# A change to a kernel

A Trainium2 kernel in raw Bass for eight cores. Each change is traced through the code before it is run; then its result is given, and at the end why.

## The inputs

From the reference program:

~~~python
kernel_name = 'mk_xattn_ffn_d2_seqx_r8_8f30dc'
~~~

The reference program's inputs, by name, type and shape, before any split over the cores:

~~~text
x: float32 [8, 128, 512]
ctx_4096: float32 [8, 128, 512]
mask_Bx1x4096_ff1: float32 [8, 1, 512]
mask_1x1xSxS2_ff0: float32 [1, 1, 128, 128]
L0_xattn_Wq: float32 [64, 128]
L0_xattn_bq: float32 [64]
L0_xattn_Wk: float32 [64, 128]
L0_xattn_bk: float32 [64]
L0_xattn_Wv: float32 [64, 128]
L0_xattn_bv: float32 [64]
L0_xattn_Wo: float32 [128, 64]
L0_xattn_bo: float32 [128]
L0_ffn_w_gate: float32 [1376, 512]
L0_ffn_w_up: float32 [1376, 512]
L0_ffn_w_down: float32 [512, 1376]
L1_xattn_Wq: float32 [4096, 512]
L1_xattn_Wk: float32 [1024, 512]
L1_xattn_Wv: float32 [1024, 512]
L1_xattn_Wo: float32 [512, 4096]
L1_xattn_q_norm_w: float32 [128]
L1_xattn_k_norm_w: float32 [128]
L1_ffn_w12: float32 [1024, 512]
L1_ffn_b12: float32 [1024]
L1_ffn_w3: float32 [512, 512]
L1_ffn_b3: float32 [512]
~~~

## The kernel

This version passes the check below. Parts that the changes do not touch are left out, as marked.

~~~python
from contextlib import ExitStack
import concourse.bass as bass
from concourse import mybir
F32 = mybir.dt.float32
FR = mybir.dt.float32r
ACT = mybir.ActivationFunctionType
ALU = mybir.AluOpType
AX_X = mybir.AxisListType.X
CORES = 8
P = 128
D = 512
KC = D // P
EPS = 1e-5
H0, DH0 = 8, 8
E0 = H0 * DH0
STACK = 32
NPATCH = D // P
MASKED = -1e30
KVH, GROUP, HD = 8, 4, 128
# ... lines 20 to 22 left out
STREAM = (["k0", "k1", "v0", "g0", "u0", "g1", "u1", "d0", "g2", "u2", "d1", "d2", "v1", "q0", "q1"]
# ... lines 24 to 26 left out
WHOLE = ("k0", "k1", "v0", "v1")
# ... lines 28 to 34 left out
DOWN = ["d0", "d1", "d2"]
GATE = ["g0", "g1", "g2"]
UP = ["u0", "u1", "u2"]
# ... lines 38 to 44 stand in the diff
def build(nc, A, out):
    with ExitStack() as ctx:
        def alloc(stack):
            return lambda name, shape, dt=F32: stack.enter_context(nc.sbuf_tensor(name, shape, dt))
        ps = ctx.enter_context(nc.psum_tensor("ps", [P, 8, 512], F32))
        g_ = alloc(ctx)
        stage = g_("stage", [P, STAGES, KC, D])
        x = g_("x", [P, D])
        xn = g_("xn", [P, D])
        hT = g_("hT", [P, KC, P])
        ctxT = g_("ctxT", [P, KC, P])
        ident = g_("ident", [P, P])
        neghalf = g_("neghalf", [P, KVH])
        stats = g_("stats", [P, 2, 6])
# ... lines 59 to 64 stand in the diff
        v = g_("v", [P, KVH, HD])
        ksum = g_("ksum", [P, KVH])
        kvar = g_("kvar", [P, KVH])
        krstd = g_("krstd", [P, KVH])
        norm_w = g_("norm_w", [P, 3])
        ones = g_("ones", [1, P])
        ones_r = g_("ones_r", [1, P], FR)
        with ExitStack() as l0:
            a_ = alloc(l0)
            ctx_nat = a_("ctx_nat", [P, D])
            wst = a_("wst", [P, 4, P])
            stack_col = a_("stack_col", [P, 6])
            q_sel = a_("q_sel", [P, 1])
# ... lines 78 to 100 stand in the diff
            mask1 = a_("mask1", [P, P])
            bias_in = a_("bias_in", [1, 3 * D])
            bias_hi = a_("bias_hi", [1, 3 * D], FR)
            bias_lo = a_("bias_lo", [1, 3 * D], FR)
            silu = a_("silu", [P, 2, D])
            gated = a_("gated", [P, 2, D])
            gT = a_("gT", [P, 2, KC, P])
            q_sq = a_("q_sq", [P, GROUP, HD])
            q_norm = a_("q_norm", [P, 2, GROUP, HD])
            qT = a_("qT", [P, 2, GROUP, P])
            qsum = a_("qsum", [P, GROUP])
            qvar = a_("qvar", [P, GROUP])
            rq = a_("rq", [P, GROUP])
            prob = a_("prob", [P, 2, GROUP, P])
            negmax = a_("negmax", [P, 2, GROUP])
            den = a_("den", [P, 2, GROUP])
            rden = a_("rden", [P, 2, GROUP])
            pT = a_("pT", [P, 2, GROUP, P])
            oT = a_("oT", [P, 2, GROUP, P])
# ... lines 120 to 130 stand in the diff
            s_done masked_ready negmax_ready exp_ready rden_ready pn_ready p_turned pT_ready
            pv_done oT_ready
# ... lines 133 to 148 stand in the diff
            return ps[:, bank:bank + 2, :].rearrange("p a (s n) -> p a s n", n=P)
        def heads(bank, n=GROUP):
            return ps[:, bank].rearrange("p (h d) -> p h d", h=n)
# ... lines 152 to 154 left out
            eng.wait_ge(w_in[slot_of(name)], 16 * (AT[name] // STAGES + 1))
        block = ctx.enter_context(nc.Block())
        @block.sync
# ... lines 158 to 168 stand in the diff
                if c >= STAGES:
                    sp.wait_ge(S["chunk_used"], c - STAGES + 1)
                n, w = PARTS.get(name, KC), WIDTH.get(name, D)
                sp.dma_start(stage[:, slot_of(name), 0:n, :w], A["weights"][c, :, 0:n, :w])\
# ... lines 173 to 175 left out
            for c in range(STAGES, len(STREAM)):
                if STREAM[c] == "q0":
                    sp.wait_ge(S["half0_ready"], 2)
                    sp.dma_start(mask1[:], A["mask1"]).then_inc(S["att_in"], 16)
                    sp.dma_start(bias_in[:], A["bias"]).then_inc(S["att_in"], 16)
                chunk_load(c)
            sp.wait_ge(S["x_ready"], 3)
            sp.dma_start(out, x[:]).then_inc(S["out_written"], 16)
            sp.wait_ge(S["out_written"], 16)
        @block.gpsimd
# ... lines 186 to 219 stand in the diff
            pool.wait_ge(S["kvar_ready"], 1)
            V.tensor_tensor(krstd[:], kvar[:], neghalf[:], ALU.pow).then_inc(S["krstd_ready"], 1)
# ... lines 222 to 228 stand in the diff
                    V.tensor_tensor(rq[:], qvar[:], neghalf[:, 0:GROUP], ALU.pow).then_inc(S["rq_ready"], 1)
                if 1 <= s <= KVH:
                    g = s - 1
                    pool.wait_ge(S["rden_ready"], g + 1)
                    V.tensor_tensor(prob[:, g % 2], prob[:, g % 2],
                                    rden[:, g % 2].unsqueeze(2).broadcast_to([P, GROUP, P]), ALU.mult)\
                     .then_inc(S["pn_ready"], 1)
                if s in BIAS_STEPS:
                    i = BIAS_STEPS.index(s)
                    cols = slice(i * D, (i + 1) * D)
                    pool.wait_ge(S["bias_hi_ready"], i + 1)
                    V.tensor_tensor(bias_lo[:, cols], bias_in[:, cols], bias_hi[:, cols].bitcast(F32), ALU.subtract)\
                     .then_inc(S["bias_lo_ready"], 1)
            ln_power(3)
        @block.scalar
# ... lines 244 to 262 stand in the diff
                copy(dst, heads(KV_BANKS[i])).then_inc(S[("k_copied", "v_copied")[i // 2]], 1)
            def exp0(u):
                act.wait_ge(S["st0_done"], u + 1)
                nc.scalar.activation(pT0[:, u], tiles(ST_BANKS[u]), ACT.Exp, scale=float(DH0) ** -0.5)\
# ... lines 267 to 296 stand in the diff
                    act.wait_ge(S["chunk_used"], used(DOWN[n - 2]))
                m = parts if rows == P else parts - 1
                last = copy(gT[:, n % 2, 0:m], heads(GT_BANK)[:, 0:m])
                if rows < P:
                    last.then_inc(S["gT_ready"], 1)
                    last = copy(gT[:rows, n % 2, m], heads(GT_BANK)[:rows, m])
                last.then_inc(S["gT_ready"], 1)
# ... lines 304 to 311 left out
            for n in range(2):
                act.wait_ge(S["kT_done"], n + 1)
                nc.scalar.activation(kT[:, 4 * n:4 * n + 4], heads(KT_BANKS[n]), ACT.Copy, scale=norm_w[:, 2:3])\
# ... lines 315 to 317 left out
            for s in range(STEPS):
                if 1 <= s <= KVH:
# ... lines 320 to 322 left out
                    copy(qT[:, g % 2], heads(QT_BANK)).then_inc(S["qT_ready"], 1)
                if s < KVH:
                    act.wait_ge(S["chunk_used"], used(f"q{s}"))
                    wait(act, S["qsum_ready"], s)
                    nc.scalar.activation(q_sq[:], heads(s % 2), ACT.Square).then_inc(S["sq_ready"], 1)
                if s in BIAS_STEPS:
                    i = BIAS_STEPS.index(s)
                    cols = slice(i * D, (i + 1) * D)
                    act.wait_ge(S["att_in"], 32)
                    copy(bias_hi[:, cols], bias_in[:, cols]).then_inc(S["bias_hi_ready"], 1)
                    if s == BIAS_STEPS[-1]:
                        copy(ones_r[:], ones[:]).then_inc(S["bias_hi_ready"], 1)
                if 1 <= s <= KVH:
                    act.wait_ge(S["negmax_ready"], g + 1)
                    for h in range(GROUP):
                        e = nc.scalar.activation(prob[:, g % 2, h], prob[:, g % 2, h], ACT.Exp,
                                                 bias=negmax[:, g % 2, h:h + 1], accum_out=den[:, g % 2, h:h + 1])
                    e.then_inc(S["exp_ready"], 1)
                if 2 <= s <= KVH + 1:
# ... lines 342 to 345 left out
                    copy(oT[:, g % 2], heads(OT_BANK)).then_inc(S["oT_ready"], 1)
            ln_evac(3)
            for j in range(2):
                act.wait_ge(*((S["half_done"], 1) if j == 0 else (S["chunk_used"], used("G"))))
                nc.scalar.activation(silu[:, j, :HALF], ps[:, j, :HALF], ACT.Silu).then_inc(S["silu_ready"], 1)
                act.wait_ge(S["g_turned"], NBLK + j + 1)
                copy(gT[:, 0, 2 * j:2 * j + 2], heads(G1T_BANKS[j])[:, 0:2]).then_inc(S["gT_ready"], 1)
# ... lines 353 to 384 stand in the diff
                                stack_col[:, 0:4:2].unsqueeze(2).broadcast_to([P, 2, 2 * P]), ALU.add)\
                 .then_inc(S["k_stack_ready"], 1)
            def max0(u):
                q, half = divmod(u, 2)
# ... lines 389 to 412 stand in the diff
            V.tensor_tensor(v_aug[:, :, :, 0:DH0],
                            ps[:, V0_BANK, 0:NPATCH * E0].rearrange("p (s h e) -> p s h e", s=NPATCH, h=H0),
                            bv0[:].rearrange("p (h e) -> p h e", e=DH0).unsqueeze(1).broadcast_to([P, NPATCH, H0, DH0]),
                            ALU.add).then_inc(S["v0_ready"], 1)
# ... lines 417 to 429 stand in the diff
            mask_gel(1)
            add0(1)
            def gate_up(n, bank, w=D):
# ... lines 433 to 444 stand in the diff
            dve.wait_ge(S["ksum_ready"], 1)
            V.tensor_scalar(kvar[:], ksum[:], 1.0 / HD, EPS, ALU.mult, ALU.add).then_inc(S["kvar_ready"], 1)
# ... lines 447 to 454 stand in the diff
                    dve.wait_ge(S["p_turned"], g + 1)
                    wait(dve, S["pv_done"], g - 1)
                    V.tensor_copy(pT[:, g % 2], heads(PT_BANK)).then_inc(S["pT_ready"], 1)
                if s < KVH:
                    dve.wait_ge(S["sq_ready"], s + 1)
# ... lines 460 to 466 stand in the diff
                    wait(dve, S["p_turned"], g - 1)
                    V.tensor_tensor(prob[:, g % 2], heads(S_BANK), mask1[:].unsqueeze(1).broadcast_to([P, GROUP, P]),
                                    ALU.add).then_inc(S["masked_ready"], 1)
                    dve.wait_ge(S["masked_ready"], g + 1)
                    V.tensor_reduce(negmax[:, g % 2], prob[:, g % 2], AX_X, ALU.max, negate=True)\
                     .then_inc(S["negmax_ready"], 1)
                if s < KVH:
                    dve.wait_ge(S["rq_ready"], s + 1)
                    wait(dve, S["q_turned"], s - 1)
                    V.tensor_tensor(q_norm[:, s % 2], heads(s % 2), rq[:].unsqueeze(2).broadcast_to([P, GROUP, HD]),
                                    ALU.mult).then_inc(S["qnorm_ready"], 1)
                if 1 <= s <= KVH:
# ... lines 479 to 485 stand in the diff
                V.tensor_tensor(gated[:, j, :HALF], ps[:, 2 + j, :HALF], silu[:, j, :HALF], ALU.mult)\
                 .then_inc(S["gated_ready"], 1)
            add_to_x(DOWN_BANK, "D")
        @block.tensor
        def _(pe):
            T = nc.tensor
            def part(name, p, o, src, start, stop, cols=None):
                chunk_in(pe, name)
                w, rows = WIDTH.get(name, D), src.shape[0]
                cols = cols or slice(0, w)
                last = T.matmul(o, src, stage[:rows, slot_of(name), p, cols], start=start, stop=stop)
                if p == PARTS.get(name, KC) - 1 and cols.stop == w:
                    last.then_inc(S["chunk_used"], 1)
                return last
            def kv(name, p):
                i = WHOLE.index(name)
                if p == 0:
# ... lines 503 to 511 stand in the diff
                if p == KC - 1:
                    last.then_inc(S["chunk_used"], 1)
            def turn(bank, src, n=KC, w=P):
                for k in range(n):
                    last = T.transpose(heads(bank)[:, k], src(k), ident[:])
# ... lines 517 to 524 stand in the diff
                                start=True, stop=True)
# ... lines 526 to 549 stand in the diff
                        cols = slice(patch * P, patch * P + P)
                        qs, ks = q_stack[rows, grp, cols], k_stack[rows, grp, cols]
                        last = T.matmul(tiles(bank)[:, a, s], ks if turned else qs, qs if turned else ks,
# ... lines 553 to 641 stand in the diff
                if n:
                    pe.wait_ge(S["gT_ready"], turned_parts(n - 1))
                for k in range(-(-w // P)):
                    cols = min(P, w - k * P)
                    last = T.transpose(heads(GT_BANK)[:cols, k], gated[:, n % 2, k * P:k * P + cols], ident[:])
                last.then_inc(S["g_turned"], 1)
            def down(n, start, stop, w=D):
                pe.wait_ge(S["gT_ready"], turned_parts(n))
                parts = -(-w // P)
                for k in range(parts):
                    rows = min(P, w - k * P)
# ... lines 653 to 660 stand in the diff
            pe.wait_ge(S["v_copied"], 1)
            turn_gated(0)
# ... lines 663 to 670 left out
            for n in range(2):
                turn(KT_BANKS[n], lambda h: k_norm[:, 4 * n + h]).then_inc(S["kT_done"], 1)
            down(2, False, True, LASTW)
            for p in range(3):
                kv("v1", p)
# ... lines 676 to 682 stand in the diff
                        part(f"o{s - 3}", h, ps[:, WO_BANK], oT[:, (s - 3) % 2, h],
                             s == 3 and h == 0, s == STEPS - 1 and h == GROUP - 1)
                if s < KVH:
                    project(f"q{s}", s % 2, range(KC if s == 1 else 2))
                if 1 <= s <= KVH:
# ... lines 688 to 690 left out
                    turn(QT_BANK, lambda h: q_norm[:, g % 2, h]).then_inc(S["q_turned"], 1)
                if s < KVH and s != 1:
                    project(f"q{s}", s % 2, range(2, KC))
                if 2 <= s <= KVH + 1:
# ... lines 695 to 697 left out
                    turn(PT_BANK, lambda h: prob[:, g % 2, h]).then_inc(S["p_turned"], 1)
                if s == STEPS - 1:
                    pe.wait_ge(S["bias_hi_ready"], 4)
                    pe.wait_ge(S["bias_lo_ready"], 3)
                    for bank, cols in ((0, slice(0, HALF)), (1, slice(HALF, D)), (2, slice(D, D + HALF)),
                                       (3, slice(D + HALF, 2 * D)), (DOWN_BANK, slice(2 * D, 3 * D))):
                        o = ps[:, bank, :cols.stop - cols.start]
                        T.matmul(o, ones_r[:], bias_hi[:, cols], start=True, stop=False)
                        T.matmul(o, ones_r[:], bias_lo[:, cols], start=False, stop=False)
# ... lines 707 to 710 left out
                if 1 <= s <= KVH:
# ... lines 712 to 714 left out
                    for h in range(GROUP):
                        last = T.matmul(heads(S_BANK)[:, h], qT[:, g % 2, h], kT[:, g], start=True, stop=True)
                    last.then_inc(S["s_done"], 1)
                if 3 <= s <= KVH:
                    output(range(2))
                if 2 <= s <= KVH + 1:
# ... lines 721 to 725 left out
                    T.matmul(ps[:, OT_BANK], v[:, g], pT[:, g % 2].rearrange("p h n -> p (h n)"), start=True, stop=True)\
                     .then_inc(S["pv_done"], 1)
# ... lines 728 to 736 stand in the diff
                    last.then_inc(S["half_done"], 1)
            def half_turn(j):
                pe.wait_ge(S["gated_ready"], NBLK + j + 1)
                for k in range(2):
                    last = T.transpose(heads(G1T_BANKS[j])[:, k], gated[:, j, k * P:(k + 1) * P], ident[:])
                last.then_inc(S["g_turned"], 1)
            def half_down(j):
                pe.wait_ge(S["gT_ready"], turned_parts(NBLK - 1) + j + 1)
                for k in range(2 * j, 2 * j + 2):
                    part("D", k, ps[:, DOWN_BANK], gT[:, 0, k], False, k == KC - 1)
# ... lines 747 to 754 left out
def kernel(**inputs):
# ... lines 756 to 759 left out
    def stack(w, group, parts):
        o = np.zeros((P,) + w.shape[1:], w.dtype)
        for h in range(4):
            for r in range(parts):
                at = STACK * h + DH0 * r
                o[at:at + DH0] = w[(4 * group + h) * DH0:(4 * group + h + 1) * DH0]
        return o
    wst = np.zeros((P, 4, P), np.float32)
    stack_col = np.zeros((P, 6), np.float32)
    mask_sel = np.zeros((1, P), np.float32)
    for grp in range(2):
# ... lines 771 to 779 left out
    wo0 = np.zeros((P, 2, P), np.float32)
# ... lines 781 to 816 left out
    for b in range(CORES):
        ctx = a["ctx_4096"][b]
# ... lines 819 to 826 left out
    A = {n[3:]: nc.dram_tensor(n, v.shape, mybir.dt.from_np(v.dtype), kind="ExternalInput").ap()
# ... lines 828 to 832 left out
~~~

## The check

Each version is built for the chip and then run in the instruction-level simulator with its race detector on. The run must end, and the outputs must be finite and agree with the reference within bounds. A version can fail by a data race, a semaphore race, a deadlock, NaN or inf, wrong values, a read of memory that it has not written, or a refusal by the build. The simulator fills memory that was never written with NaN and refuses most reads of bytes that still belong to an earlier tile.

## Change 1, to the kernel above

~~~diff
--- before.py
+++ after.py
@@ -38,7 +38,7 @@
 HALF = D // 2
 BIAS_STEPS = (3, 4, 5)
 STEPS = KVH + 3
-FILL = 12
+FILL = 16
 def wait(eng, sem, value):
     if value > 0:
         eng.wait_ge(sem, value)
@@ -59,6 +59,7 @@
         meanvar = g_("meanvar", [P, 2])
         vareps = g_("vareps", [P, 1])
         rstd = g_("rstd", [P, 1])
+        q_eps = g_("q_eps", [P, 1])
         k_raw = g_("k_raw", [P, KVH, HD])
         k_norm = g_("k_norm", [P, KVH, HD])
         kT = g_("kT", [P, KVH, P])
@@ -78,23 +79,25 @@
             q_bias = a_("q_bias", [P, 2])
             wv0 = a_("wv0", [P, E0])
             bv0 = a_("bv0", [P, E0])
-            sel_rows = a_("sel_rows", [2, P + 1])
+            sel_f32 = a_("sel_f32", [2, STACK * 4])
+            sel_rows = a_("sel_rows", [2, STACK * 4], FR)
             mask_row = a_("mask_row", [1, D])
             mask_step = a_("mask_step", [1, D])
-            key_rows = a_("key_rows", [2, D])
+            key_ones = a_("key_ones", [2, D])
+            key_rows = a_("key_rows", [2, D], FR)
             q_stack = a_("q_stack", [P, 2, D])
             k_stack = a_("k_stack", [P, 2, D])
-            v_aug = a_("v_aug", [P, NPATCH, H0, DH0 + 1])
+            v_aug = a_("v_aug", [P, NPATCH, H0, STACK])
             neg_pad = a_("neg_pad", [P, 2, 4, P])
             pT0 = a_("pT0", [P, 4, 2, 4, P])
-            rden0 = a_("rden0", [P, NPATCH, H0])
+            o_raw = a_("o_raw", [P, 2, 4, P])
+            rden0 = a_("rden0", [P, 2, 4 * GROUP])
             o_tile = a_("o_tile", [P, NPATCH, E0])
             gel = a_("gel", [P, 2, P])
             gel_masked = a_("gel_masked", [P, 2, P])
             wo0 = a_("wo0", [P, 2, P])
-            bo0 = a_("bo0", [P, 1])
+            bo_row = a_("bo_row", [1, P])
             mask_g = a_("mask_g", [P, 2, P])
-            mask_b = a_("mask_b", [P, D])
             zeros = a_("zeros", [P, D], mybir.dt.bfloat16)
         with ExitStack() as l1:
             a_ = alloc(l1)
@@ -120,11 +123,11 @@
         names = """x_in wst_in early_in ctxT_in ctx_in value_in late_in att_in out_written
             ident_zero ident_ready const_ready zeros_ready
             chunk_used
-            ln_step ln_rstd xn_ready ln_turned hT_ready
-            sel_zero key_zero wst_ready q_sel_ready q_bias_ready mask_step_ready mask_ready factor_ready
-            k_stack_done q_stack_done k_stack_ready q_stack_ready v0_done v0_ready vaug_ready neg_zero
-            s0_done max0_ready max_done max_ready st0_done exp0_ready pv0_done rden0_ready o0_ready
-            oT0_done gelu_ready gel_ready wo0_done bo_ready xb_ready half0_ready stats_ready x_ready
+            stats_ready mean_ready var_ready ln_rstd xn_ready ln_turned hT_ready q_eps_ready
+            sel_zero sel_built sel_ready ones_built key_ready wst_ready q_sel_ready q_bias_ready mask_step_ready
+            mask_ready factor_ready k_stack_done q_stack_done k_stack_ready q_stack_ready q_max_ready
+            v0_done v0_ready vaug_zero vaug_ready neg_zero s0_done max0_ready max_turned st0_done exp0_ready pv0_done
+            o_raw_ready o_raw_turned rden0_ready o0_ready oT0_done gelu_ready gel_ready wo0_done half0_ready x_ready
             k_copied v_copied ksq_ready ksum_ready kvar_ready krstd_ready knorm_ready kT_done kT_copied
             half_done silu_ready gated_ready g_turned gT_ready
             sq_ready qsum_ready qvar_ready rq_ready qnorm_ready q_turned qT_ready
@@ -133,16 +136,17 @@
             bias_hi_ready bias_lo_ready""".split()
         S = {n: ctx.enter_context(nc.semaphore(n)) for n in names}
         w_in = [ctx.enter_context(nc.semaphore(f"w_in{i}")) for i in range(STAGES)]
-        K0_BANK, Q0_BANK = 4, 6
-        ST_BANKS = 4, 0, 2, 4
-        V0_BANK, PV0_BANK, WO0_BANKS, OT0_BANKS = 3, 6, (1, 4), (2, 3)
-        KV_BANKS = 0, 5, 6, 6
-        LN_BANK, GT_BANK, DOWN_BANK = 4, 6, 7
+        K0_BANK, Q0_BANK, V0_BANK = 4, 6, 3
+        S_BANKS = 0, 2, 4, 2
+        MAX_BANKS = 0, 2
+        ST_BANKS = 0, 4, 2, 0
+        PV0_BANKS, TURN0_BANKS = (4, 2), (5, 3)
+        KV_BANKS = 6, 7, 6, 6
+        LN_BANKS = 4, 5
+        GT_BANK, DOWN_BANK = 6, 7
         KT_BANKS = 4, 5
         G1T_BANKS = 6, 4
         QT_BANK, S_BANK, PT_BANK, OT_BANK, WO_BANK = 2, 3, 4, 5, 6
-        def pv0(q):
-            return ps[:, PV0_BANK + q, 0:2 * H0 * (DH0 + 1)].rearrange("p (a h e) -> p a h e", a=2, h=H0)
         def pair_cols(q):
             return slice(2 * P * q, 2 * P * (q + 1))
         def tiles(bank):
@@ -158,11 +162,11 @@
         def _(sp):
             sp.dma_start(x[:], A["x"]).then_inc(S["x_in"], 16)
             sp.dma_start(wst[:], A["wst"]).then_inc(S["wst_in"], 16)
-            sp.dma_start(stack_col[:], A["stack_col"]).then_inc(S["early_in"], 16)
-            sp.dma_start(mask_row[:], A["mask"]).then_inc(S["early_in"], 16)
-            sp.wait_ge(S["sel_zero"], 1)
-            sp.dma_start(sel_rows[0:1, 0:P], A["mask_sel"]).then_inc(S["early_in"], 16)
-            sp.dma_start(sel_rows[1:2, 1:P + 1], A["mask_sel"]).then_inc(S["early_in"], 16)
+            sp.dma_start(ctx_nat[:], A["ctx"]).then_inc(S["ctx_in"], 16)
+            sp.dma_start(wv0[:], A["wv0"]).then_inc(S["ctx_in"], 16)
+            sp.dma_start(bv0[:], A["bv0"].partition_broadcast(P)).then_inc(S["value_in"], 16)
+            sp.dma_start(norm_w[:, 0:2], A["norm_w"]).then_inc(S["late_in"], 16)
+            sp.dma_start(bo_row[:], A["bo0"].rearrange("d o -> o d")).then_inc(S["late_in"], 16)
             sp.dma_start(ctxT[:], A["ctxT"]).then_inc(S["ctxT_in"], 16)
             def chunk_load(c):
                 name = STREAM[c]
@@ -186,34 +190,31 @@
         def _(pool):
             V = nc.gpsimd
             V.memset(neghalf[:], -0.5).then_inc(S["const_ready"], 1)
-            V.memset(sel_rows[:], 0.0).then_inc(S["sel_zero"], 1)
             V.memset(zeros[:], 0.0).then_inc(S["zeros_ready"], 1)
+            V.memset(key_ones[:], 1.0).then_inc(S["ones_built"], 1)
+            V.memset(sel_f32[:], 0.0).then_inc(S["sel_zero"], 1)
             V.memset(ident[:], 0.0).then_inc(S["ident_zero"], 1)
             V.memset(ones[:], 1.0).then_inc(S["const_ready"], 1)
-            V.memset(v_aug[:], 1.0).then_inc(S["vaug_ready"], 1)
+            V.memset(v_aug[:], 0.0).then_inc(S["vaug_zero"], 1)
+            pool.wait_ge(S["sel_zero"], 1)
+            V.affine_select(out=sel_f32[:].rearrange("p (h c) -> p h c", c=STACK),
+                            in_=sel_f32[:].rearrange("p (h c) -> p h c", c=STACK),
+                            compare_op=ALU.not_equal, fill=1.0, base=-3 * DH0,
+                            pattern=[[0, 4], [1, STACK]], channel_multiplier=-1).then_inc(S["sel_built"], 1)
             pool.wait_ge(S["ident_zero"], 1)
             V.affine_select(out=ident[:], in_=ident[:], compare_op=ALU.not_equal, fill=1.0, base=0,
                             pattern=[[-1, P]], channel_multiplier=1).then_inc(S["ident_ready"], 1)
-            V.memset(key_rows[:], 1.0).then_inc(S["key_zero"], 1)
             def ln_power(i):
-                pool.wait_ge(S["ln_step"], 2 * i + 2)
+                pool.wait_ge(S["var_ready"], i + 1)
                 V.tensor_tensor(rstd[:], vareps[:], neghalf[:, 0:1], ALU.pow).then_inc(S["ln_rstd"], 1)
             pool.wait_ge(S["const_ready"], 2)
             pool.wait_ge(S["wst_in"], 16)
             V.memset(wst[:].rearrange("p m (h c) -> p m h c", c=STACK)[:, 1::2, :, DH0:3 * DH0], 0.0)\
              .then_inc(S["wst_ready"], 1)
             ln_power(0)
-            pool.wait_ge(S["early_in"], 16 * 4)
-            pool.wait_ge(S["key_zero"], 1)
-            V.tensor_scalar(mask_step[:], mask_row[:], 0.0, -MASKED, ALU.is_gt, ALU.mult).then_inc(S["mask_step_ready"], 1)
-            pool.wait_ge(S["mask_step_ready"], 1)
-            V.tensor_scalar(key_rows[0:1, :], mask_step[:], MASKED, None, ALU.add).then_inc(S["mask_ready"], 1)
             V.memset(neg_pad[:], 0.0).then_inc(S["neg_zero"], 1)
-            pool.wait_ge(S["late_in"], 16 * 6)
-            V.tensor_scalar(mask_b[:], mask_b[:], bo0[:], None, ALU.mult).then_inc(S["bo_ready"], 1)
-            pool.wait_ge(S["bo_ready"], 1)
-            pool.wait_ge(S["xn_ready"], 2)
-            V.tensor_tensor(x[:], x[:], mask_b[:], ALU.add).then_inc(S["xb_ready"], 1)
+            pool.wait_ge(S["vaug_zero"], 1)
+            V.memset(v_aug[:, :, :, DH0:DH0 + 1], 1.0).then_inc(S["vaug_ready"], 1)
             ln_power(1)
             pool.wait_ge(S["k_copied"], 2)
             V.tensor_tensor(k_norm[:], k_raw[:], k_raw[:], ALU.mult).then_inc(S["ksq_ready"], 1)
@@ -222,7 +223,6 @@
             pool.wait_ge(S["krstd_ready"], 1)
             V.tensor_tensor(k_norm[:], k_raw[:], krstd[:].unsqueeze(2).broadcast_to([P, KVH, HD]), ALU.mult)\
              .then_inc(S["knorm_ready"], 1)
-            ln_power(2)
             for s in range(STEPS):
                 if s < KVH:
                     pool.wait_ge(S["qvar_ready"], s + 1)
@@ -244,19 +244,21 @@
         def _(act):
             def copy(o, i):
                 return nc.scalar.activation(o, i, ACT.Copy)
-            act.dma_start(ctx_nat[:], A["ctx"]).then_inc(S["ctx_in"], 16)
-            act.dma_start(wv0[:], A["wv0"]).then_inc(S["ctx_in"], 16)
-            act.dma_start(bv0[:], A["bv0"].partition_broadcast(P)).then_inc(S["value_in"], 16)
+            act.dma_start(mask_row[:], A["mask"]).then_inc(S["early_in"], 16)
+            act.dma_start(stack_col[:], A["stack_col"]).then_inc(S["early_in"], 16)
             mask_pairs = A["mask"].rearrange("o (q a n) -> o a q n", q=2, a=2)
-            for dst, src in ((mask_b[:], A["mask"].rearrange("a s -> (a s)").partition_broadcast(P)),
-                             (bo0[:], A["bo0"]), (wo0[:], A["wo0"]), (norm_w[:, 0:2], A["norm_w"]),
-                             (mask_g[0:E0], mask_pairs[0, 0].partition_broadcast(E0)),
-                             (mask_g[E0:P], mask_pairs[0, 1].partition_broadcast(E0))):
-                act.dma_start(dst, src).then_inc(S["late_in"], 16)
+            act.dma_start(mask_g[0:E0], mask_pairs[0, 0].partition_broadcast(E0)).then_inc(S["late_in"], 16)
+            act.dma_start(mask_g[E0:P], mask_pairs[0, 1].partition_broadcast(E0)).then_inc(S["late_in"], 16)
+            act.dma_start(wo0[:], A["wo0"]).then_inc(S["late_in"], 16)
+            act.wait_ge(S["sel_built"], 1)
+            copy(sel_rows[:], sel_f32[:]).then_inc(S["sel_ready"], 1)
+            act.wait_ge(S["ones_built"], 1)
+            copy(key_rows[:], key_ones[:]).then_inc(S["key_ready"], 1)
             def q_evac(q):
+                act.wait_ge(S["q_stack_done"], q + 1)
                 for g in range(2):
-                    nc.scalar.activation(q_stack[:, g, pair_cols(q)], ps[:, Q0_BANK + q, g * 2 * P:(g + 1) * 2 * P], ACT.Identity,
-                                         bias=q_bias[:, g:g + 1]).then_inc(S["q_stack_ready"], 1)
+                    nc.scalar.activation(q_stack[:, g, pair_cols(q)], ps[:, Q0_BANK + q, g * 2 * P:(g + 1) * 2 * P],
+                                         ACT.Identity, bias=q_bias[:, g:g + 1]).then_inc(S["q_stack_ready"], 1)
             def kv_copy(i):
                 act.wait_ge(S["chunk_used"], used(WHOLE[i]))
                 dst = (k_raw, v)[i // 2][:, 4 * (i % 2):4 * (i % 2) + 4]
@@ -267,30 +269,25 @@
                   .then_inc(S["exp0_ready"], 1)
             def gelu0(q):
                 act.wait_ge(S["oT0_done"], q + 1)
-                nc.scalar.activation(gel[:, q], ps[:, OT0_BANKS[q], 0:P], ACT.Gelu).then_inc(S["gelu_ready"], 1)
+                nc.scalar.activation(gel[:, q], ps[:, PV0_BANKS[q], 0:P], ACT.Gelu).then_inc(S["gelu_ready"], 1)
             act.wait_ge(S["q_bias_ready"], 1)
-            for q in range(2):
-                act.wait_ge(S["q_stack_done"], q + 1)
-                q_evac(q)
-            act.wait_ge(S["max_done"], 1)
             q_evac(0)
-            exp0(0)
-            act.wait_ge(S["max_done"], 2)
             q_evac(1)
-            exp0(1)
-            exp0(2)
-            exp0(3)
+            for u in range(4):
+                exp0(u)
             gelu0(0)
+            gelu0(1)
             kv_copy(0)
-            gelu0(1)
             kv_copy(1)
             def ln_evac(i):
-                act.wait_ge(S["ln_turned"], i)
-                copy(hT[:], heads(LN_BANK)).then_inc(S["hT_ready"], 1)
+                for half in range(2):
+                    act.wait_ge(S["ln_turned"], 2 * i - 1 + half)
+                    copy(hT[:, 2 * half:2 * half + 2], heads(LN_BANKS[half])[:, 0:2]).then_inc(S["hT_ready"], 1)
             def gate(n, bank, w=D):
                 act.wait_ge(S["chunk_used"], used(GATE[n]))
+                act.wait_ge(S["ln_rstd"], 2)
                 wait(act, S["gated_ready"], n - 1)
-                nc.scalar.activation(silu[:, n % 2, :w], ps[:, bank, :w], ACT.Silu).then_inc(S["silu_ready"], 1)
+                nc.scalar.activation(silu[:, n % 2, :w], ps[:, bank, :w], ACT.Silu, scale=rstd[:]).then_inc(S["silu_ready"], 1)
             def gated_evac(n, parts=KC, rows=P):
                 act.wait_ge(S["g_turned"], n + 1)
                 if n >= 2:
@@ -353,32 +350,45 @@
         @block.vector
         def _(dve):
             V = nc.vector
-            def stats_of(i, half):
-                n = D // 2
-                V.bn_stats(stats[:, half], x[:, half * n:(half + 1) * n]).then_inc(S["stats_ready"], 1)
-            def normalize(i, halves=1):
-                dve.wait_ge(S["stats_ready"], 2 * i + 2)
-                V.bn_aggr(meanvar[:], stats[:]).then_inc(S["ln_step"], 1)
-                dve.wait_ge(S["ln_step"], 2 * i + 1)
-                V.tensor_scalar(vareps[:], meanvar[:, 1:2], EPS, None, ALU.add).then_inc(S["ln_step"], 1)
-                dve.wait_ge(S["ln_rstd"], i + 1)
-                for q in range(2):
-                    V.tensor_scalar(xn[:, pair_cols(q)], x[:, pair_cols(q)], meanvar[:, 0:1], rstd[:],
+            def stats_of(half=None):
+                n = HALF
+                src = x[:] if half is None else x[:, half * n:(half + 1) * n]
+                V.bn_stats(stats[:, half or 0], src).then_inc(S["stats_ready"], 1)
+            def mean_of(i, parts=1):
+                dve.wait_ge(S["stats_ready"], i + 1 + (i >= 1))
+                V.bn_aggr(meanvar[:], stats[:, 0:parts]).then_inc(S["mean_ready"], 1)
+                dve.wait_ge(S["mean_ready"], i + 1)
+            def variance(i):
+                V.tensor_scalar(vareps[:], meanvar[:, 1:2], EPS, None, ALU.add).then_inc(S["var_ready"], 1)
+            def normalize(i, parts=1):
+                dve.wait_ge(S["ln_rstd"], 1 if i == 0 else 3)
+                n = D // parts
+                for h in range(parts):
+                    V.tensor_scalar(xn[:, h * n:(h + 1) * n], x[:, h * n:(h + 1) * n], meanvar[:, 0:1], rstd[:],
                                     ALU.subtract, ALU.mult).then_inc(S["xn_ready"], 1)
-            def layer_norm(i):
-                dve.wait_ge(S["x_ready"], i - 1)
+            def center(i, parts=1):
+                mean_of(i, parts)
                 for half in range(2):
-                    stats_of(i, half)
-                normalize(i)
-            dve.wait_ge(S["x_in"], 16)
-            for half in range(2):
-                stats_of(0, half)
-            normalize(0)
-            dve.wait_ge(S["early_in"], 16 * 4)
+                    cols = slice(half * HALF, (half + 1) * HALF)
+                    V.tensor_scalar(xn[:, cols], x[:, cols], meanvar[:, 0:1], None, ALU.subtract).then_inc(S["xn_ready"], 1)
+                variance(i)
+                if i == 2:
+                    dve.wait_ge(S["var_ready"], i + 1)
+                    V.tensor_scalar(q_eps[:], vareps[:], EPS, None, ALU.mult).then_inc(S["q_eps_ready"], 1)
+            dve.wait_ge(S["early_in"], 32)
+            V.tensor_scalar(mask_step[:], mask_row[:], 0.0, -MASKED, ALU.is_gt, ALU.mult).then_inc(S["mask_step_ready"], 1)
             V.scalar_tensor_tensor(q_sel[:], stack_col[:, 4:5], 1.0, stack_col[:, 5:6], ALU.add, ALU.add)\
              .then_inc(S["q_sel_ready"], 1)
+            dve.wait_ge(S["mask_step_ready"], 1)
+            dve.wait_ge(S["key_ready"], 1)
+            V.tensor_scalar(key_rows[0:1, :], mask_step[:], MASKED, None, ALU.add).then_inc(S["mask_ready"], 1)
+            dve.wait_ge(S["x_in"], 16)
+            stats_of()
+            mean_of(0)
+            variance(0)
             dve.wait_ge(S["q_sel_ready"], 1)
             V.tensor_scalar(q_bias[:], stack_col[:, 1:4:2], q_sel[:], None, ALU.mult).then_inc(S["q_bias_ready"], 1)
+            normalize(0, 2)
             def k_evac(q):
                 dve.wait_ge(S["k_stack_done"], q + 1)
                 V.tensor_tensor(k_stack[:, :, pair_cols(q)], ps[:, K0_BANK + q].rearrange("p (g n) -> p g n", g=2),
@@ -389,24 +399,32 @@
                 dve.wait_ge(S["s0_done"], u + 1)
                 V.tensor_reduce(neg_pad[:, q].rearrange("p s (h c) -> p h s c", c=STACK)
                                 [:, 2 * half:2 * half + 2, :, 3 * DH0 + 1],
-                                tiles(2 * half), AX_X, ALU.max, negate=True).then_inc(S["max0_ready"], 1)
+                                tiles(S_BANKS[u]), AX_X, ALU.max, negate=True).then_inc(S["max0_ready"], 1)
+            def q_max(q):
+                dve.wait_ge(S["max_turned"], q + 1)
+                stack = q_stack[:, :, pair_cols(q)].rearrange("p g (s n) -> p s g n", n=P)
+                V.tensor_tensor(stack, ps[:, MAX_BANKS[q]].rearrange("p (s g n) -> p s g n", s=2, g=2), stack, ALU.add)\
+                 .then_inc(S["q_max_ready"], 1)
+            def o_evac(q):
+                dve.wait_ge(S["pv0_done"], q + 1)
+                V.tensor_copy(o_raw[:, q], heads(PV0_BANKS[q])).then_inc(S["o_raw_ready"], 1)
             def out0(q):
-                dve.wait_ge(S["pv0_done"], q + 1)
-                both = slice(2 * q, 2 * q + 2)
-                V.reciprocal(rden0[:, both].unsqueeze(3), pv0(q)[:, :, :, DH0:DH0 + 1]).then_inc(S["rden0_ready"], 1)
+                dve.wait_ge(S["o_raw_turned"], q + 1)
+                o = ps[:, TURN0_BANKS[q]].rearrange("p (h c) -> p h c", c=STACK)
+                V.reciprocal(rden0[:, q].unsqueeze(2), o[:, :, DH0:DH0 + 1]).then_inc(S["rden0_ready"], 1)
                 dve.wait_ge(S["rden0_ready"], q + 1)
-                V.tensor_tensor(o_tile[:, both].rearrange("p s (h e) -> p s h e", e=DH0), pv0(q)[:, :, :, 0:DH0],
-                                rden0[:, both].unsqueeze(3).broadcast_to([P, 2, H0, DH0]), ALU.mult)\
+                V.tensor_tensor(o_tile[:, 2 * q:2 * q + 2].rearrange("p s (h e) -> p (s h) e", e=DH0), o[:, :, 0:DH0],
+                                rden0[:, q].unsqueeze(2).broadcast_to([P, 4 * GROUP, DH0]), ALU.mult)\
                  .then_inc(S["o0_ready"], 1)
             def mask_gel(q):
                 dve.wait_ge(S["gelu_ready"], q + 1)
                 V.tensor_tensor(gel_masked[:, q], gel[:, q], mask_g[:, q], ALU.mult).then_inc(S["gel_ready"], 1)
             def add0(q):
                 dve.wait_ge(S["wo0_done"], q + 1)
-                V.tensor_tensor(x[:, pair_cols(q)], ps[:, WO0_BANKS[q], 0:2 * P], x[:, pair_cols(q)], ALU.add)\
+                V.tensor_tensor(x[:, pair_cols(q)], ps[:, TURN0_BANKS[q], 0:2 * P], x[:, pair_cols(q)], ALU.add)\
                  .then_inc(S["half0_ready"], 1)
                 dve.wait_ge(S["half0_ready"], q + 1)
-                stats_of(1, q)
+                stats_of(q)
             dve.wait_ge(S["vaug_ready"], 1)
             dve.wait_ge(S["value_in"], 16)
             dve.wait_ge(S["v0_done"], 1)
@@ -417,13 +435,19 @@
             k_evac(0)
             k_evac(1)
             dve.wait_ge(S["neg_zero"], 1)
-            for u in range(4):
-                max0(u)
-            dve.wait_ge(S["late_in"], 16 * 6)
+            max0(0)
+            max0(1)
+            dve.wait_ge(S["q_stack_ready"], 4)
+            q_max(0)
+            max0(2)
+            max0(3)
+            q_max(1)
+            dve.wait_ge(S["late_in"], 16 * 5)
             V.tensor_scalar(norm_w[:, 2:3], norm_w[:, 0:1], norm_w[:, 1:2], float(HD) ** -0.5,
                             ALU.mult, ALU.mult).then_inc(S["factor_ready"], 1)
-            dve.wait_ge(S["xb_ready"], 1)
+            o_evac(0)
             out0(0)
+            o_evac(1)
             mask_gel(0)
             out0(1)
             add0(0)
@@ -433,12 +457,13 @@
                 dve.wait_ge(S["silu_ready"], n + 1)
                 dve.wait_ge(S["chunk_used"], used(UP[n]))
                 wait(dve, S["g_turned"], n - 1)
-                V.tensor_tensor(gated[:, n % 2, :w], ps[:, bank, :w], silu[:, n % 2, :w], ALU.mult)\
+                V.scalar_tensor_tensor(gated[:, n % 2, :w], ps[:, bank, :w], rstd[:], silu[:, n % 2, :w],
+                                       ALU.mult, ALU.mult)\
                  .then_inc(S["gated_ready"], 1)
             def add_to_x(bank, last):
                 dve.wait_ge(S["chunk_used"], used(last))
                 V.tensor_tensor(x[:], x[:], ps[:, bank], ALU.add).then_inc(S["x_ready"], 1)
-            normalize(1)
+            center(1, 2)
             gate_up(0, 1)
             dve.wait_ge(S["ksq_ready"], 1)
             V.tensor_reduce(ksum[:], k_norm[:], AX_X, ALU.add).then_inc(S["ksum_ready"], 1)
@@ -447,8 +472,11 @@
             gate_up(1, 3)
             gate_up(2, 1, LASTW)
             add_to_x(DOWN_BANK, "d2")
-            layer_norm(2)
+            dve.wait_ge(S["x_ready"], 1)
+            stats_of()
+            center(2)
             dve.wait_ge(S["att_in"], 32)
+            dve.wait_ge(S["q_eps_ready"], 1)
             for s in range(STEPS):
                 if 2 <= s <= KVH + 1:
                     g = s - 2
@@ -460,7 +488,7 @@
                     V.tensor_reduce(qsum[:], q_sq[:], AX_X, ALU.add).then_inc(S["qsum_ready"], 1)
                     dve.wait_ge(S["qsum_ready"], s + 1)
                     wait(dve, S["rq_ready"], s)
-                    V.tensor_scalar(qvar[:], qsum[:], 1.0 / HD, EPS, ALU.mult, ALU.add).then_inc(S["qvar_ready"], 1)
+                    V.tensor_scalar(qvar[:], qsum[:], 1.0 / HD, q_eps[:], ALU.mult, ALU.add).then_inc(S["qvar_ready"], 1)
                 if 1 <= s <= KVH:
                     g = s - 1
                     dve.wait_ge(S["s_done"], g + 1)
@@ -479,7 +507,11 @@
                     dve.wait_ge(S["exp_ready"], g + 1)
                     V.reciprocal(rden[:, g % 2], den[:, g % 2]).then_inc(S["rden_ready"], 1)
             add_to_x(WO_BANK, f"o{KVH - 1}")
-            layer_norm(3)
+            dve.wait_ge(S["x_ready"], 2)
+            stats_of()
+            mean_of(3)
+            variance(3)
+            normalize(3)
             for j in range(2):
                 dve.wait_ge(S["silu_ready"], NBLK + j + 1)
                 dve.wait_ge(*((S["half_done"], 2) if j == 0 else (S["chunk_used"], used("U"))))
@@ -503,9 +535,9 @@
                     chunk_in(pe, name)
                     if i == 0:
                         pe.wait_ge(S["ctxT_in"], 16)
-                        pe.wait_ge(S["exp0_ready"], 2)
+                        pe.wait_ge(S["q_stack_ready"], 2)
                     elif i == 1:
-                        pe.wait_ge(S["exp0_ready"], 4)
+                        pe.wait_ge(S["q_stack_ready"], 4)
                     else:
                         pe.wait_ge(S[("k_copied", "v_copied")[i - 2]], 1)
                 last = T.matmul(ps[:, KV_BANKS[i]], ctxT[:, p], stage[:, slot_of(name), p], start=p == 0, stop=p == KC - 1)
@@ -517,8 +549,10 @@
                 return last
             pe.wait_ge(S["ident_ready"], 1)
             pe.wait_ge(S["zeros_ready"], 1)
-            for _ in range(FILL):
-                T.matmul(ps[:, 0], zeros[:, 0:P], zeros[:], start=True, stop=True)
+            def fill(bank, n):
+                for _ in range(n):
+                    T.matmul(ps[:, bank], zeros[:, 0:P], zeros[:], start=True, stop=True)
+            fill(0, FILL)
             pe.wait_ge(S["ctx_in"], 32)
             for s in range(NPATCH):
                 last = T.matmul(ps[:, V0_BANK, s * E0:(s + 1) * E0], ctx_nat[:, s * P:(s + 1) * P], wv0[:],
@@ -526,24 +560,26 @@
             last.then_inc(S["v0_done"], 1)
             def group(g):
                 return slice(g * 2 * P, (g + 1) * 2 * P)
-            def stacks(q):
-                if q == 0:
-                    pe.wait_ge(S["wst_ready"], 1)
+            def k_stacks(q):
                 pe.wait_ge(S["xn_ready"], q + 1)
-                cols = pair_cols(q)
                 for g in range(2):
-                    T.matmul(ps[:, K0_BANK + q, group(g)], wst[:, 2 * g], xn[:, cols], start=g == 0, stop=False)
-                for g in range(2):
-                    last = T.matmul(ps[:, Q0_BANK + q, group(g)], wst[:, 2 * g + 1], xn[:, cols], start=g == 0, stop=g == 1)
-                last.then_inc(S["q_stack_done"], 1)
+                    T.matmul(ps[:, K0_BANK + q, group(g)], wst[:, 2 * g], xn[:, pair_cols(q)], start=g == 0, stop=False)
+                pe.wait_ge(S["sel_ready"], 1)
                 pe.wait_ge(S["mask_ready"], 1)
                 for g in range(2):
-                    last = T.matmul(ps[:, K0_BANK + q, group(g)], sel_rows[:, 0:P], key_rows[:, cols], start=False, stop=g == 1)
+                    last = T.matmul(ps[:, K0_BANK + q, group(g)], sel_rows[:], key_rows[:, pair_cols(q)],
+                                    start=False, stop=g == 1)
                 last.then_inc(S["k_stack_done"], 1)
+            def q_stacks(q):
+                pe.wait_ge(S["wst_ready"], 1)
+                for g in range(2):
+                    last = T.matmul(ps[:, Q0_BANK + q, group(g)], wst[:, 2 * g + 1], xn[:, pair_cols(q)],
+                                    start=g == 0, stop=g == 1)
+                last.then_inc(S["q_stack_done"], 1)
             def score_tiles(bank, u, turned):
                 q, half = divmod(u, 2)
                 for s in range(4):
-                    grp, patch = s // 2, 2 * q + s % 2
+                    patch, grp = 2 * q + s // 2, s % 2
                     for a in range(2):
                         h = 2 * half + a
                         rows = slice(STACK * h, STACK * h + STACK)
@@ -553,89 +589,99 @@
                                         start=True, stop=True)
                 return last
             def scores(u):
-                q, half = divmod(u, 2)
-                pe.wait_ge(S["k_stack_ready"], q + 1)
+                q = u // 2
+                pe.wait_ge(S["k_stack_ready"], (1, 1, 2, 2)[u])
                 pe.wait_ge(S["q_stack_ready"], 2 * q + 2)
                 if u == 1:
                     pe.wait_ge(S["v0_ready"], 1)
-                if u >= 2:
-                    pe.wait_ge(S["max0_ready"], u - 1)
-                score_tiles(2 * half, u, False).then_inc(S["s0_done"], 1)
-            def add_max(q):
+                if u == 3:
+                    pe.wait_ge(S["max0_ready"], 2)
+                score_tiles(S_BANKS[u], u, False).then_inc(S["s0_done"], 1)
+            def turn_max(q):
                 pe.wait_ge(S["max0_ready"], 2 * q + 2)
                 for s in range(4):
-                    last = T.matmul(ps[:, Q0_BANK + q, s * P:(s + 1) * P], neg_pad[:, q, s], ident[:],
-                                    start=False, stop=s == 3, skip_group_check=True)
-                last.then_inc(S["max_done"], 1)
+                    last = T.transpose(heads(MAX_BANKS[q])[:, s], neg_pad[:, q, s], ident[:])
+                last.then_inc(S["max_turned"], 1)
             def scores_turned(u):
-                q, half = divmod(u, 2)
-                pe.wait_ge(S["q_stack_ready"], 4 + 2 * q + 2)
-                if u == 0:
-                    pe.wait_ge(S["k_stack_ready"], 2)
-                elif u < 3:
-                    pe.wait_ge(S["max0_ready"], u + 2)
-                else:
+                pe.wait_ge(S["q_max_ready"], u // 2 + 1)
+                if u == 1:
+                    pe.wait_ge(S["max0_ready"], 3)
+                if u == 3:
                     pe.wait_ge(S["exp0_ready"], 1)
                 score_tiles(ST_BANKS[u], u, True).then_inc(S["st0_done"], 1)
-            def times_v0(u):
-                q, half = divmod(u, 2)
-                pe.wait_ge(S["exp0_ready"], u + 1)
-                for a in range(2):
-                    for s in range(4):
-                        patch, head = 2 * q + s % 2, 4 * (s // 2) + 2 * half + a
-                        last = T.matmul(pv0(q)[:, s % 2, head], pT0[:, u, a, s], v_aug[:, patch, head],
+            def times_v0(q):
+                pe.wait_ge(S["exp0_ready"], 2 * q + 2)
+                for s in range(4):
+                    for h in range(4):
+                        half, a = divmod(h, 2)
+                        last = T.matmul(heads(PV0_BANKS[q])[STACK * h:STACK * h + STACK, s],
+                                        v_aug[:, 2 * q + s // 2, 4 * (s % 2) + h], pT0[:, 2 * q + half, a, s],
                                         start=True, stop=True)
-                if half == 1:
-                    last.then_inc(S["pv0_done"], 1)
+                last.then_inc(S["pv0_done"], 1)
+            def turn_raw(q):
+                pe.wait_ge(S["o_raw_ready"], q + 1)
+                turn(TURN0_BANKS[q], lambda s: o_raw[:, q, s]).then_inc(S["o_raw_turned"], 1)
             def turn_o0(q):
                 pe.wait_ge(S["o0_ready"], q + 1)
-                T.transpose(ps[:, OT0_BANKS[q], 0:P], o_tile[:, 2 * q:2 * q + 2].rearrange("p a e -> p (a e)"), ident[:])\
+                T.transpose(ps[:, PV0_BANKS[q], 0:P], o_tile[:, 2 * q:2 * q + 2].rearrange("p a e -> p (a e)"), ident[:])\
                  .then_inc(S["oT0_done"], 1)
+            def bias_patches(q):
+                pe.wait_ge(S["late_in"], 16 * 5)
+                T.matmul(ps[:, TURN0_BANKS[q], 0:2 * P], bo_row[:], mask_row[:, pair_cols(q)], start=True, stop=False)
             def out_patches(q):
                 pe.wait_ge(S["gel_ready"], q + 1)
                 for a in range(2):
-                    last = T.matmul(ps[:, WO0_BANKS[q], a * P:(a + 1) * P], wo0[:, a], gel_masked[:, q],
-                                    start=True, stop=True)
+                    last = T.matmul(ps[:, TURN0_BANKS[q], a * P:(a + 1) * P], wo0[:, a], gel_masked[:, q],
+                                    start=False, stop=a == 1)
                 last.then_inc(S["wo0_done"], 1)
-            stacks(0)
-            stacks(1)
+            k_stacks(0)
+            q_stacks(0)
+            k_stacks(1)
             scores(0)
+            q_stacks(1)
             scores(1)
+            fill(6, 4)
             scores(2)
-            add_max(0)
+            turn_max(0)
             scores(3)
+            fill(7, 3)
             scores_turned(0)
+            fill(7, 2)
             scores_turned(1)
-            add_max(1)
+            kv("k0", 0)
+            turn_max(1)
+            kv("k0", 1)
             times_v0(0)
+            kv("k0", 2)
             scores_turned(2)
+            scores_turned(3)
+            turn_raw(0)
+            kv("k0", 3)
+            turn_o0(0)
+            bias_patches(0)
             times_v0(1)
-            scores_turned(3)
-            kv("k0", 0)
-            times_v0(2)
-            turn_o0(0)
-            kv("k0", 1)
-            times_v0(3)
-            pe.wait_ge(S["late_in"], 16 * 6)
-            kv("k0", 2)
+            kv("k1", 0)
+            turn_raw(1)
             out_patches(0)
-            kv("k0", 3)
+            kv("k1", 1)
             turn_o0(1)
-            kv("k1", 0)
-            kv("k1", 1)
+            bias_patches(1)
+            kv("k1", 2)
             out_patches(1)
-            kv("k1", 2)
             kv("k1", 3)
-            for p in range(3):
+            for p in range(2):
                 kv("v0", p)
             def ln_turn(i):
-                pe.wait_ge(S["xn_ready"], 2 * i + 2)
-                turn(LN_BANK, lambda k: xn[:, k * P:(k + 1) * P]).then_inc(S["ln_turned"], 1)
-            def ln_wait(i):
-                pe.wait_ge(S["hT_ready"], i)
+                for half in range(2):
+                    pe.wait_ge(S["xn_ready"], 2 * i + 1 + half if i < 3 else 7)
+                    turn(LN_BANKS[half], lambda k: xn[:, (2 * half + k) * P:(2 * half + k + 1) * P], 2)\
+                        .then_inc(S["ln_turned"], 1)
+            def ln_wait(i, k):
+                pe.wait_ge(S["hT_ready"], 2 * i - 1 + k // 2)
             def project(name, bank, parts=range(KC), start=True):
                 w = WIDTH.get(name, D)
                 for k in parts:
+                    ln_wait(1 if name in GATE + UP else 2, k)
                     part(name, k, ps[:, bank, :w], hT[:, k], start and k == 0, k == KC - 1)
             def turn_gated(n, w=D):
                 pe.wait_ge(S["gated_ready"], n + 1)
@@ -653,8 +699,8 @@
                     part(DOWN[n], k, ps[:, DOWN_BANK], gT[:rows, n % 2, k],
                          start and k == 0, stop and k == parts - 1)
             ln_turn(1)
+            kv("v0", 2)
             kv("v0", 3)
-            ln_wait(1)
             project("g0", 0)
             project("u0", 1)
             project("g1", 2)
@@ -676,7 +722,6 @@
             pe.wait_ge(S["kT_copied"], 2)
             ln_turn(2)
             kv("v1", 3)
-            ln_wait(2)
             for s in range(STEPS):
                 def output(parts):
                     for h in parts:
@@ -728,9 +773,9 @@
                 if s >= 3:
                     output(range(2, GROUP))
             ln_turn(3)
-            ln_wait(3)
             def half_project(name, bank, j):
                 for k in range(KC):
+                    ln_wait(3, k)
                     last = part(name, k, ps[:, bank, :HALF], hT[:, k], False, k == KC - 1,
                                 slice(j * HALF, (j + 1) * HALF))
                 if j == 0:
~~~

### Trace

1. Diff inventory.
 - Constants and buffers: FILL goes to 16; new `q_eps`, `sel_f32`, `key_ones`, `o_raw`, `bo_row`; `v_aug` widened to 32; `sel_rows` and `key_rows` become FR; `mask_b` and `bo0` dropped.
 - Semaphores and bank maps are renamed.
 - SP and ACT: DMAs redistributed. `late_in` now totals 5, `early_in` 2.
 - Pool: selector built on chip, two-step `v_aug`, `ln_power(2)` and the x-bias removed.
 - ACT: FR copies, single `q_evac`, split `ln_evac`, Silu scaled by `rstd`.
 - DVE: `center`, `q_max`, `o_evac`, new `out0`, `q_eps`.
 - PE: split stacks, `turn_max`, turned PV, `bias_patches`, fills, split LN turns.

2. DMA counts. `late_in`: SP sends `norm_w`, `bo_row`; ACT sends two `mask_g` and `wo0`, so 80 is the full total and both waits are `16 * 5`. `early_in` is 32 from `mask_row` and `stack_col`. `ctx_in` is 32. Every wait is for a full total, so no partial count can satisfy one.

3. Is `wst` read before it lands? `k_stacks` waits only `xn_ready` and then reads `wst[:, 2 * g]`. `xn_ready` comes from `normalize(0, 2)`, which waits `ln_rstd` 1. Pool issues that power after `pool.wait_ge(S["wst_in"], 16)`, so the load is ordered. The Pool memset touches `[:, 1::2]`, the odd blocks; `q_stacks` reads those and waits `wst_ready`.

4. Selector. `affine_select` evaluates c - 24 - p, so row 0 gets 1 at c = 24 and row 1 at c = 25 in each group of 32, after `sel_zero`. ACT copies to FR after `sel_built`; PE waits `sel_ready`. `key_rows` is filled by ACT, then row 0 by DVE after `key_ready`; PE's `mask_ready` covers both. Column 25 matches `3 * DH0 + 1` in `max0`. K = 2 FR operands of width 128 and 256 accumulate over fp32 matmuls; FR and fp32 matmuls also share a group, in the other order, where `bias_hi` with `ones_r` starts it in the same kernel. -1e30 may be rounded, but the same `k_stack` row feeds both score passes, so the maximum is consistent.

5. Layer-norm counts. `stats_ready`: 1, then two in `add0` to 3, then 4 and 5; `mean_of` asks for 1, 3, 4, 5. `var_ready` runs 1 to 4, Pool asks for 1, 2 and 4. `ln_rstd` ends at 3, and `normalize(3)` asks for 3. `xn_ready`: 2, 4, 6, 7; `ln_turn` asks for 3/4, 5/6, 7/7. `hT_ready` asks for 1/2, 3/4, 5/6. All agree.

6. Is `vareps` or `rstd` overwritten early? `variance(2)` follows `gate_up`, whose `silu_ready` came from ACT after `ln_rstd` 2, so `ln_power(1)` has read `vareps`. `ln_power(3)` needs `var_ready` 4, after every FFN use of `rstd`.

7. Algebra. Silu(rstd·g) times rstd·u equals the normalised form. For q, the centred value is q·sqrt(var+eps); `q_eps` = (var+eps)·EPS makes `rq` cancel that factor exactly. `q_eps_ready` is waited before the loop.

8. PSUM, first half. K stacks 4, 5; Q stacks 6, 7; V0 3.
 - `scores(0)` takes 0–1. `scores(1)` takes 2–3 behind `v0_ready`.
 - `fill(6, 4)` follows `scores(0)`'s `q_stack_ready` 2, so ACT has left bank 6.
 - `scores(2)` takes 4–5 behind `k_stack_ready` 2 and `q_stack_ready` 4; this also frees bank 7 for its fills.
 - `turn_max(0)` bank 0 waits `max0_ready` 2. `scores(3)` on 2–3 has the same bound.
 - `scores_turned(0)` waits `q_max_ready` 1, so DVE has read bank 0.
 - `scores_turned(1)` on 4–5 waits `max0_ready` 3, `turn_max(1)` waits 4.

9. PSUM, second half.
 - `times_v0(0)` bank 4 waits `exp0_ready` 2, which ended the read of 4–5; `turn_raw(0)` then uses 5.
 - `scores_turned(2)` on 2–3 waits `q_max_ready` 2; `scores_turned(3)` on 0–1 waits `exp0_ready` 1.
 - `times_v0(1)` bank 2 waits `exp0_ready` 4; `turn_raw(1)` uses 3.
 - `turn_o0(q)` reuses 4 or 2 after `o0_ready`, hence after `o_evac`. `bias_patches(q)` follows it, so `out0` has finished with 5 or 3.
 - `ln_turn(1)` on 4 and 5 waits `xn_ready` 3, after both `add0` calls.

10. Does the bias group accumulate? `bias_patches` starts over 256 columns, setting every bit; `out_patches` adds with `start=False`. The Trainium skill's PSUM page states that such a matmul adds where the bit is set. Between the two, other PE work goes to other banks. The term is bo[p]·mask[n], as before. `mask_row` arrived before `mask_ready`.

11. Value layout. Output [32,128] goes to partitions 32h, one quadrant each, with start and stop per tile, so clears harm nothing. Patch `2q + s // 2` and head `4 * (s % 2) + h` match `score_tiles`. After the turn, the 16 groups are (patch, grp, h), matching `o_tile`'s `(s h)`. Column 8 is the denominator; `vaug_zero` orders zero and one memsets, so columns 9–31 are finite.

12. `q_max` in place: scores of the pair are finished (`max0` waited `s0_done`), and both evacuations by `q_stack_ready` 4. One PSUM operand only, three free dims. The transposed `neg_pad` is zero outside rows 25, so other rows are unchanged.

13. Deadlock? DVE: max 0, 1, q_max 0, max 2, 3, q_max 1, o_evac 0, out0 0, o_evac 1, gel 0, out0 1. PE supplies `turn_max(0)`, `scores(3)`, `turn_max(1)`, `times_v0(0)`, `turn_raw(0)`, `turn_o0(0)`, `times_v0(1)`, `turn_raw(1)`, `out_patches(0)` in that order. ACT runs four exps, two gelus, then copies. Pool reaches `vaug_ready` before `ln_power(1)`. Each wait has an earlier producer.

14. Later reuse. k1 moves to bank 7, and `down(0)` comes after `v_copied`, behind ACT's k copies. `v0` in bank 6 waits `k_copied` 1. `ln_turn(3)` now also takes OT bank 5; `xn_ready` 7 rests on the final output chunk, which read `oT`, hence after ACT's copy.

15. Aliasing and space. The l1 tiles overlay l0. SP reloads only at `half0_ready` 2, after the last l0 matmul; `silu` waits g0's `chunk_used`. l0 grows by about 8 KB to roughly 57 KB against about 54 KB for l1, so the shared region grows about 4 KB. `STAGES` is left out, so the total cannot be formed.

16. Forecast: no fault is found. The riskiest new access is the fill and chunk traffic in banks 6 and 7 right behind `q_evac`, closed by `pe.wait_ge(S["q_stack_ready"], 2 * q + 2)`. Residual doubt is space and builder rules for FR written by DVE. The version should pass.

Verdict before the run: it passes the check (chance of passing: 82 in 100).

### Result

The version passed the check. It also gave the right result on a Trainium2 chip.

## Why change 1 passed

A near version failed with a data race:

~~~text
RaceCondition: Single-core race (core 0)
WRITE(xn) without proper synchronization with prior op READ(xn) which is PE instruction #172, but this WRITE is only synchronized with PE instructions through #168.
Prior Instruction I-860 :  PE Matmult wait:S[xn_ready]>=2 out=[dt.float32@ps_set+2048:[[4096, 128], [1, 128]]] in=[dt.float32@ident_set:[[128, 128], [1, 128]], dt.float32@xn_set:[[512, 128], [1, 128]]] start_tensor_calc=True stop_tensor_calc=True is_transpose=True tile_size=(128, 128) tile_position=(0, 0) 
[cut]
~~~

From that version to this one:

~~~diff
--- before.py
+++ after.py
@@ -674,5 +674,5 @@
             def ln_turn(i):
                 for half in range(2):
-                    pe.wait_ge(S["xn_ready"], 2 * i + half if i < 3 else 6)
+                    pe.wait_ge(S["xn_ready"], 2 * i + 1 + half if i < 3 else 7)
                     turn(LN_BANKS[half], lambda k: xn[:, (2 * half + k) * P:(2 * half + k + 1) * P], 2)\
                         .then_inc(S["ln_turned"], 1)
~~~

The rule is in the code: `xn_ready` is a running count, so each transpose must wait for the increment of the write it reads. `normalize(0, 2)` brings it to 2, `center(1, 2)` to 3 and 4, `center(2)` to 5 and 6, and the single-part `normalize(3)` to 7. The line `2 * i + 1 + half if i < 3 else 7` asks for 3/4, 5/6 and 7/7, matching exactly.

The near version's `2 * i + half if i < 3 else 6` asks for 2/3, 4/5 and 6/6, one short each time. Its message shows a PE transpose against `ident` waiting `S[xn_ready]>=2`, reading `xn` from column 0 into `ps` offset 2048, which is bank 4 (4 × 512), `LN_BANKS[0]`: the first transpose of `ln_turn(1)`. Count 2 was already reached by `normalize(0, 2)`, so nothing held that read behind `center(1, 2)`. The message does not name the WRITE, but only that call's first-half `tensor_scalar` fits: `normalize(0, 2)` precedes count 2, the second half writes other columns, and the later writers of `xn` wait for chunks that come after this read. It was ordered with PE only through #168, the read being #172.

With 3 the read follows the write. The next writer, `center(2)`, comes after `add_to_x(DOWN_BANK, "d2")`, whose chunk depends on these transposes through `hT`.

The trace in hindsight. Step 5 decided it: its `xn_ready` totals 2, 4, 6, 7 and thresholds 3/4, 5/6, 7/7 recount correctly and are where the near version differs. Step 16 ranked another place riskiest, the chunk traffic behind `q_evac`.

Step 2 is too wide: "Every wait is for a full total". The `w_in` wait is `16 * (AT[name] // STAGES + 1)`, a running count per slot; the named DMA semaphores do wait for full totals.

Step 14 rests on left-out lines for the `oT` wait. Step 15's sizes recount to 57,508 bytes for l0 and 53,904 for l1; the total stayed open. The pass settles the space doubt and the builder's acceptance of FR written by DVE, and the chip result supports the values.

To carry over. When a change alters how many increments each stage gives a running semaphore, list the cumulative count after every producer and check each consumer's threshold against the exact write it reads, because a threshold one short is already met by the write before the one that is read.
